# A change to a kernel

A Trainium2 kernel in raw Bass. Each change is traced through the code before it is run; then its result is given, and at the end why.

## The inputs

From the reference program:

~~~python
kernel_name = 'mk_conv_preact_d2_conv_nchw32_r2_8fecf5'
~~~

The reference program's inputs, by name, type and shape:

~~~text
x: float32 [8, 32, 192, 192]
L0_conv_w_off: float32 [64, 32, 3, 3]
L0_conv_b_off: float32 [64]
L0_conv_w_dcn: float32 [32, 32, 3, 3]
L0_conv_b_dcn: float32 [32]
L1_conv_w1: float32 [32, 64]
L1_conv_b1: float32 [64]
L1_conv_w2: float32 [64, 288]
L1_conv_b2: float32 [288]
~~~

## The kernel

This version passes the check below. Parts that the changes do not touch are left out, as marked.

~~~python
from contextlib import ExitStack
import numpy as np
import concourse.bass as bass
from concourse import mybir
F32 = mybir.dt.float32
BF16 = mybir.dt.bfloat16
U16 = mybir.dt.uint16
ALU = mybir.AluOpType
ACT = mybir.ActivationFunctionType
P = 128
C = 32
G = P // C
B, H, W = 8, 192, 192
HW = H * W
WP = W + 2
NB = 4
CHUNKS = H // (G * NB)
TOTAL = B * CHUNKS
# ... lines 19 to 26 left out
XS, SS, YS, HS = 3, 3, 17, 4
ABOVE, MID, BELOW = 0, 1, 2
BANK = 512
Q = 2
CQ = C // Q
PAIRS = W // 2
PW = PAIRS + 2
# ... lines 34 to 40 stand in the diff
K_ALL = P + CQ + TAPS + 1
M_LOC, V_LOC, M_REL, V_SQ, M_SQ, DEV, DEV_SQ, V_ALL, V_EPS, D_STD = (
    slice(i, i + 1) for i in range(10))
C_XM, C_XV, C_OB, C_DB, C_YM, C_HID, C_TAP, C_WB = 0, 1, 2, 4, 6, 8, 9, 9 + TAPS
BANDS = [(g, o) for o in range(2) for g in range(G) if 0 <= g - o <= 2]
LOADED = 16 * 10
X_STEPS, Y_STEPS = 9, 10
LERPS = 7
# ... lines 49 to 51 left out
def s_dmas(n):
    return 2 + (n % CHUNKS % SS == 0) + 2 * (n % CHUNKS == CHUNKS - 1)
def r_dmas(n):
    return 1
def h_dmas(n):
    return 3 if n % CHUNKS == CHUNKS - 1 or n % YS == YS - 1 else 2
def ring(n, slots, dmas):
    return 16 * sum(dmas(m) for m in range(n % slots, n + 1, slots))
EDGES = 4
def y_rows(b):
    return sum(2 + (CHUNKS * m % YS > (CHUNKS * m + CHUNKS - 1) % YS) for m in range(b))
def pads_set(n):
    b, j = divmod(n, CHUNKS)
    return PADDED * b + (min(j, 2) + 1 if j < CHUNKS - 1 else PADDED)
def small_order():
    order = [("xm", 0), ("xv", 0), ("ob", 0)]
    for b in range(B + 1):
        if b:
            order += [("ym", b - 1), ("hid", b - 1), ("tap", b - 1), ("wb", b - 1)]
# ... lines 71 to 73 left out
SMALL = small_order()
def block_kernel(nc, x, planes, w_off, b_off, w_dcn, b_dcn, w1, b1, w2, b2, consts, xr, w_edge, out):
    with ExitStack() as ctx:
        def sb(name, shape, dt=F32):
            return ctx.enter_context(nc.sbuf_tensor(name, shape, dt))
        def sem(name):
            return ctx.enter_context(nc.semaphore(name))
        xv = [sb(f"xv{s}", [P, 3, NB, WP]) for s in range(XS)]
        nb = [sb(f"nb{s}", [P, 3, NB, W]) for s in range(2)]
# ... lines 83 to 88 left out
        yr = sb("yr", [P, YS * NB, Q, PW])
        yh = sb("yh", [P, HS * NB, Q, PW])
        yf = sb("yf", [P, 2, Q, PW])
        ypad = [sb(f"ypad{s}", [P, Q, PW]) for s in range(2)]
# ... lines 93 to 128 left out
        mvy = sb("mvy", [P, 2])
# ... lines 130 to 135 left out
        tapr = sb("tapr", [P, TAPS])
        tap = sb("tap", [P, TAPS])
        ob = [sb(f"ob{s}", [P, 2]) for s in range(2)]
        db = [sb(f"db{s}", [P, Q]) for s in range(2)]
        wb = sb("wb", [P, Q])
        z = ctx.enter_context(nc.psum_tensor("z", [P, 2, 2, BANK], F32))
        dc = ctx.enter_context(nc.psum_tensor("dc", [P, Q, BANK], F32))
        dw = ctx.enter_context(nc.psum_tensor("dw", [P, BANK], F32))
        sm = ctx.enter_context(nc.psum_tensor("sm", [P, BANK], F32))
# ... lines 145 to 147 left out
        first_sum = sem("first_sum")
        x_in = [sem(f"x_in{s}") for s in range(XS)]
        st_in = [sem(f"st_in{s}") for s in range(2)]
        r_in = [sem(f"r_in{s}") for s in range(YS)]
# ... lines 152 to 157 stand in the diff
        piv = sem("piv")
        centred = sem("centred")
        bo_half = sem("bo_half")
        st_used = sem("st_used")
        x_row = sem("x_row")
# ... lines 163 to 167 left out
        z_read = sem("z_read")
# ... lines 169 to 175 left out
        y_done = sem("y_done")
        y_sq = sem("y_sq")
        dw_mm = sem("dw_mm")
        o_done = sem("o_done")
        small = sem("small")
        small_rd = sem("small_rd")
# ... lines 182 to 195 left out
        def wait(eng, s, value):
            if value > 0:
                eng.wait_ge(s, value)
        def first_tile(t, i):
            return t[:].rearrange("p k q w -> p (k q w)")[:, SW * i:SW * (i + 1)]
        def s_at(n):
# ... lines 202 to 213 stand in the diff
                b, j = divmod(n, CHUNKS)
                k = j * NB
                wait(sp, x_free, n - XS + 1)
                v, done = xv[n % XS], x_in[n % XS]
                for view in range(3):
                    line, k0, k1 = P * k + C * (view - 1), 0, NB
                    if j == 0 and view == ABOVE:
                        sp.dma_start(v[C:P, view, 0, 1:W + 1], lines[b, 0:P - C, :]).then_inc(done, 16)
                        k0 = 1
                    if j == CHUNKS - 1 and view == BELOW:
                        sp.dma_start(v[0:P - C, view, NB - 1, 1:W + 1],
                                     lines[b, H * C - P + C:H * C, :]).then_inc(done, 16)
                        k1 = NB - 1
                    sp.dma_start(v[:, view, k0:k1, 1:W + 1],
                                 blocks_of(b, line + P * k0, k1 - k0)).then_inc(done, 16)
            def st_load(b, i):
                wait(sp, st_used, b * STILES + i - 1)
                if b == 1 and i == 0:
                    sp.wait_ge(first_sum, STILES)
                sp.dma_start(st[i % 2][:], planes[b, i]).then_inc(st_in[i % 2], 16)
            def residual(n):
                b, j = divmod(n, CHUNKS)
                k = y_at(n)
                wait(sp, dw_mm, Q * (n - YS + 1))
                if n >= YS:
                    sp.wait_ge(y_sh[(n - YS) % HS], ring(n - YS, HS, h_dmas))
                sp.dma_start(yr[:, k:k + NB], xr[b, j]).then_inc(r_in[n % YS], 16)
            def s_shift(n):
                b, j = divmod(n, CHUNKS)
                k, done = s_at(n), s_sh[n % SS]
                sp.wait_ge(sampled, n + 1)
                sp.wait_ge(s_pads, SS * b + min(j + 1, SS))
                wait(sp, dcn_mm, 2 * (n - 2))
                lo, hi = slice(0, P // 2), slice(P // 2, P)
                sp.dma_start(sh[lo, k:k + NB, :], sr[hi, k:k + NB, :]).then_inc(done, 16)
                if j == 0:
                    sp.dma_start(se[hi, b % 2, :], sr[lo, k, :]).then_inc(se_in[b % 2], 16)
                    sp.dma_start(fe[2 * C:3 * C, b % 2, :], sr[0:C, k, :]).then_inc(done, 16)
                    sp.dma_start(sh[hi, k:k + NB - 1, :], sr[lo, k + 1:k + NB, :]).then_inc(done, 16)
                elif k == 0:
                    sp.dma_start(sh[hi, SS * NB - 1, :], sr[lo, 0, :]).then_inc(done, 16)
                    sp.dma_start(sh[hi, 0:NB - 1, :], sr[lo, 1:NB, :]).then_inc(done, 16)
                else:
                    sp.dma_start(sh[hi, k - 1:k + NB - 1, :], sr[lo, k:k + NB, :]).then_inc(done, 16)
                if j == CHUNKS - 1:
                    sp.wait_ge(se_in[b % 2], 16 * (b // 2 + 1))
                    sp.dma_start(sh[hi, k + NB - 1, :], se[hi, b % 2, :]).then_inc(done, 16)
# ... lines 261 to 283 stand in the diff
                sp.dma_start(out[b, :, NB * j:NB * j + NB], ot[n % 2][:]).then_inc(o_out[n % 2], 16)
            for i in range(STILES):
# ... lines 286 to 306 stand in the diff
        def _(pe):
            halves = (slice(0, 2 * C), slice(2 * C, P))
            def conv(acc, weights, whole, moved):
                for kx in range(3):
                    for m, view in zip(halves, (whole, moved)):
                        last = nc.tensor.matmul(acc[m], weights[:, kx, :], view[:, :, kx:kx + W],
                                                start=kx == 0, stop=kx == 2)
                return last
            def offsets(n, i):
                b, j = divmod(n, CHUNKS)
                v = xv[n % XS]
                if i == 0:
                    pe.wait_ge(x_in[n % XS], ring(n, XS, x_dmas))
                    pe.wait_ge(pads, pads_set(n))
                    if j == 0:
                        pe.wait_ge(wo_ok, b + 1)
                wait(pe, z_read, 2 * (n - 1) + i + 1)
                for h in range(2):
                    k = slice(HALF * h, HALF * h + HALF)
                    last = conv(z[:, i, h, 0:HALF * W], wos[b % 2][:, i], v[:, ABOVE, k, :], v[:, BELOW, k, :])
                last.then_inc(off_mm, 1)
            def deform(n, q):
                b, j = divmod(n, CHUNKS)
                k = s_at(n)
                if q == 0:
                    if j == 0:
                        pe.wait_ge(wd_ok, b + 1)
                    pe.wait_ge(s_sh[n % SS], ring(n, SS, s_dmas))
                    if j < CHUNKS - 1:
                        pe.wait_ge(s_sh[(n + 1) % SS], ring(n + 1, SS, s_dmas))
# ... lines 337 to 339 left out
                wait(pe, y_done, Q * (n - 1) + q + 1)
                weights = wds[b % 2]
                whole, moved = sr[:, k:k + NB], sh[:, k:k + NB]
                for kx in range(3):
                    for r, view in enumerate((whole, moved)):
                        for h in range(2):
# ... lines 346 to 349 left out
                            last = nc.tensor.matmul(dc[m, q, 0:NB * PAIRS], weights[:, kx, q], view[:, :, cols],
                                                    start=first, stop=final)
                if j == CHUNKS - 1:
                    n3 = (NB - 1) * PAIRS
                    for kx in range(3):
                        for h in range(2):
                            m = slice(C * (2 + h), C * (2 + h) + C)
                            last = nc.tensor.matmul(dc[m, q, n3:n3 + PAIRS], wde[:, kx, q],
                                                    fe[:, b % 2, kx + h:kx + h + W - 1:2], start=False, stop=kx == 2)
                last.then_inc(dcn_mm, 1)
            def depthwise(n, q):
                b, j = divmod(n, CHUNKS)
# ... lines 362 to 379 stand in the diff
            def small_turn(what, b):
                wait(pe, small_rd, SMALL[what, b])
            def average(what, b, col, src):
                small_turn(what, b)
                nc.tensor.matmul(sm[:, col:col + src.shape[1]], kc[:, K_AVG], src, start=True, stop=True)\
# ... lines 385 to 388 left out
            def x_var(b):
                pe.wait_ge(x_step, X_STEPS * b + 7)
                average("xv", b, C_XV, xn[:, V_ALL])
            def x_biases(b):
# ... lines 393 to 395 left out
                for i in range(2):
                    for m in halves:
                        nc.tensor.matmul(sm[m, C_OB + i:C_OB + i + 1], wo_sum[:, i], mean, start=True, stop=True)
                for q in range(Q):
                    for g in range(G):
                        last = nc.tensor.matmul(sm[C * g:C * g + C, C_DB + q:C_DB + q + 1], wd_sum[:, q], mean,
                                                start=True, stop=True)
                last.then_inc(small, 1)
            def y_means(b):
                pe.wait_ge(y_tot, b + 1)
                average("ym", b, C_YM, yn[:, 0:2])
            def hidden(b):
                pe.wait_ge(y_step, Y_STEPS * b + 7)
                small_turn("hid", b)
                for q in range(Q):
                    last = nc.tensor.matmul(sm[:, C_HID:C_HID + 1], w1r[:, q], pooled[:, q:q + 1],
                                            start=q == 0, stop=q == Q - 1)
                last.then_inc(small, 1)
            def taps(b):
                small_turn("tap", b)
                for t in range(TAPS // 2):
                    last = nc.tensor.matmul(sm[:, C_TAP + t:C_TAP + TAPS:TAPS // 2], w2r[:, t, :], hid[:],
                                            start=True, stop=True)
                last.then_inc(small, 1)
            def y_bias(b):
                pe.wait_ge(wy_ok, b + 1)
                small_turn("wb", b)
                for q in range(Q):
                    for t in range(2):
                        for m in halves:
                            last = nc.tensor.matmul(sm[m, C_WB + q:C_WB + q + 1], wy[b % 2][:, q, t], my_neg[:],
                                                    start=t == 0, stop=t == 1)
                last.then_inc(small, 1)
            pe.wait_ge(loaded, LOADED)
# ... lines 430 to 456 stand in the diff
                        x_mean(b + 1)
                    if o == 10:
# ... lines 459 to 464 stand in the diff
                b, j = divmod(n, CHUNKS)
                s = n % 2
                d = (du, dv)[i][s]
                act.wait_ge(off_mm, 2 * n + i + 1)
                wait(act, sampled, n - 1)
                nc.scalar.activation(d[:].rearrange("p (h k) w -> p h (k w)", h=2),
                                     z[:, i, :, 0:HALF * W], ACT.Tanh, bias=ob[b % 2][:, i:i + 1], scale=0.5)\
                    .then_inc(z_read, 1)
                act.wait_ge(z_read, 2 * n + i + 1)
            def side(n, i):
                s = n % 2
                nc.scalar.activation((mu, mv)[i][s][:], (du, dv)[i][s][:], ACT.Relu, scale=-1.0)\
                    .then_inc(prepped, 1)
                if i == 1 and n % CHUNKS in (0, CHUNKS - 1):
                    mirror_row(n)
            def size(n, i):
                d = (du, dv)[i][n % 2]
                nc.scalar.activation(d[:], d[:], ACT.Abs, scale=0.5).then_inc(prepped, 1)
            def sides(n):
                s, v = n % 2, xv[n % XS]
                act.wait_ge(x_in[n % XS], ring(n, XS, x_dmas))
                act.wait_ge(pads, pads_set(n))
                wait(act, sampled, n - 1)
                nc.scalar.activation(nb[s][:, :, :, 1:W], v[:, :, :, 1:W], ACT.Copy)
                nc.scalar.activation(nb[s][:, :, :, 0:1], v[:, :, :, 2:3], ACT.Copy).then_inc(sided, 1)
            def mirror_row(n):
# ... lines 491 to 493 left out
                kw = dict(func=ACT.Identity, bias=half[q]) if top else dict(func=ACT.Copy)
                nc.scalar.activation(out=mv[n % 2][q, k, :], in_=zero[q, 0:W], **kw).then_inc(mirror, 1)
            def finish(n, h):
                act.wait_ge(dw_mm, 2 * n + h + 1)
                if h == 0:
                    wait(act, o_out[n % 2], 16 * (n // 2))
                nc.scalar.activation(ot[n % 2][:, :, h], dw_bank(n, h).rearrange("p (k w) -> p k w", w=OW),
                                     ACT.Identity, bias=wb[:, h:h + 1]).then_inc(o_done, 1)
# ... lines 502 to 511 left out
            def y_square(n):
                b, j = divmod(n, CHUNKS)
                k = y_at(n)
                act.wait_ge(y_done, Q * (n + 1))
                wait(act, y_sq, n)
                nc.scalar.activation(junk[:].rearrange("p (k q w) -> p k q w", q=Q, w=PAIRS),
                                     yr[:, k:k + NB, :, 1:PAIRS + 1], ACT.Square, bias=nmx[b % 2][:], accum_out=ys2[b % 2][:, j:j + 1])\
                    .then_inc(y_sq, 1)
# ... lines 520 to 526 left out
            def y_totals(b):
                act.wait_ge(y_sq, (b + 1) * CHUNKS)
                sums = ys1[b % 2]
                nc.scalar.activation(yj[:, 0:Q], sums[:], ACT.Identity, scale=1.0 / CNT, accum_out=yn[:, 0:1])
                for q in range(Q):
                    nc.scalar.activation(yj[:, Q + q], sums[:, q], ACT.Identity, scale=Q / CNT,
                                         accum_out=ymq[:, q:q + 1])
                nc.scalar.activation(ys2[b % 2][:], ys2[b % 2][:], ACT.Identity, scale=1.0 / CNT,
                                     accum_out=yn[:, 1:2]).then_inc(y_tot, 1)
            def read(what, b, dst, src, func=ACT.Identity, **kw):
                act.wait_ge(small, SMALL[what, b] + 1)
                nc.scalar.activation(dst, src, func, **kw).then_inc(small_rd, 1)
            def hidden_read(b):
                act.wait_ge(small, SMALL["hid", b] + 1)
                for half_of, m in enumerate((slice(0, HID), slice(HID, P))):
                    last = nc.scalar.activation(hid[m, half_of:half_of + 1], sm[m, C_HID:C_HID + 1], ACT.Relu,
                                                bias=b1c[m], scale=1.0 / (2 * G))
                last.then_inc(small_rd, 1)
            def off_bias(b):
                act.wait_ge(small, SMALL["ob", b] + 1)
                nc.scalar.activation(ob[b % 2][:, 0:1], sm[:, C_OB:C_OB + 1], ACT.Identity, bias=bo[:, 0:1],
                                     scale=0.5)
                nc.scalar.activation(ob[b % 2][:, 1:2], sm[:, C_OB + 1:C_OB + 2], ACT.Identity,
                                     bias=bo[:, 1:2], scale=0.5)
                for q in range(Q):
                    last = nc.scalar.activation(db[b % 2][:, q:q + 1], sm[:, C_DB + q:C_DB + q + 1], ACT.Identity,
                                                bias=bd[:, q:q + 1])
                last.then_inc(small_rd, 1)
                act.wait_ge(small_rd, SMALL["ob", b] + 1)
            act.wait_ge(piv, 1)
            for i in range(STILES):
                act.wait_ge(first_in[i], 16)
                wait(act, st_used, i - 1)
                nc.scalar.activation(first_tile(yh, i % 2), first_tile(yr, i), ACT.Square, bias=npiv[:],
# ... lines 561 to 563 left out
            act.wait_ge(loaded, LOADED)
            nc.scalar.activation(bo[:], bo[:], ACT.Copy, scale=0.5).then_inc(bo_half, 1)
            act.wait_ge(bo_half, 1)
            read("xm", 0, mx[0][:], sm[:, C_XM:C_XM + 1])
# ... lines 568 to 619 stand in the diff
                m3 = mu[s][:].bitcast(U16).unsqueeze(1).to_broadcast([P, 3, NB, W])
                nc.vector.copy_predicated(q[:, :, :, 1:W - 1], m3[:, :, :, 1:W - 1],
                                          v[:, :, :, 3:W + 1]).then_inc(lerp, 1)
                m1 = mv[s][:].bitcast(U16)
                dve.wait_ge(prepped, 4 * n + 3)
                if j in (0, CHUNKS - 1):
                    dve.wait_ge(mirror, 2 * b + 1 + (j > 0))
# ... lines 627 to 632 stand in the diff
                nc.vector.tensor_tensor(two, two, own, ALU.subtract).then_inc(lerp, 1)
                dve.wait_ge(lerp, at + 4)
                dve.wait_ge(prepped, 4 * n + 4)
                nc.vector.tensor_tensor(two, two, u2, ALU.mult).then_inc(lerp, 1)
                dve.wait_ge(lerp, at + 5)
# ... lines 638 to 640 left out
                dve.wait_ge(lerp, at + 6)
                nc.vector.tensor_tensor(q[:, ABOVE], q[:, ABOVE], dv[s][:], ALU.mult).then_inc(lerp, 1)
                wait(dve, dcn_mm, 2 * (n - 2))
                if n >= SS:
                    dve.wait_ge(s_sh[n % SS], ring(n - SS, SS, s_dmas))
                dve.wait_ge(lerp, at + 7)
                nc.vector.tensor_tensor(sr[:, k:k + NB, 1:W + 1], q[:, ABOVE], q[:, MID], ALU.add)\
                    .then_inc(sampled, 1)
            def evacuate(n):
                b, j = divmod(n, CHUNKS)
                k = y_at(n)
                dve.wait_ge(r_in[n % YS], ring(n, YS, r_dmas))
                if j == 0:
                    dve.wait_ge(small_rd, SMALL["ob", b] + 1)
                for q in range(Q):
                    y = yr[:, k:k + NB, q, 1:PAIRS + 1]
                    dve.wait_ge(dcn_mm, Q * n + q + 1)
                    nc.vector.scalar_tensor_tensor(
                        out=y, in0=dc[:, q, 0:NB * PAIRS].rearrange("p (k w) -> p k w", w=PAIRS),
                        scalar=db[b % 2][:, q:q + 1], in1=y, op0=ALU.add, op1=ALU.add,
                        accum_out=ys1[b % 2][:, q, j:j + 1]).then_inc(y_done, 1)
            dve.wait_ge(cleared, 3)
            dve.wait_ge(piv, 1)
            for i in range(STILES):
                dve.wait_ge(first_in[i], 16)
                wait(dve, first_sum, i)
                nc.vector.scalar_tensor_tensor(
# ... lines 668 to 678 stand in the diff
            def pivot(b):
                src = yr[:, 0, 0, 0:1] if b == 0 else st[0][:, 0:1]
                if b == 0:
                    pool.wait_ge(first_in[0], 16)
# ... lines 683 to 685 left out
            def x_norm_mean(b):
                at = b * X_STEPS
# ... lines 688 to 690 left out
                pool.wait_ge(x_step, at + 2)
                tt(xn[:, V_LOC], xn[:, V_SQ], xn[:, M_SQ], ALU.subtract).then_inc(x_step, 1)
            def x_norm_var(b):
                at = b * X_STEPS
                pool.wait_ge(small_rd, SMALL["xm", b] + 1)
                ts(nmx[b % 2][:], mx[b % 2][:], -1.0, None, ALU.mult).then_inc(x_step, 1)
                pool.wait_ge(x_step, at + 4)
                tt(xn[:, DEV], xn[:, M_LOC], nmx[b % 2][:], ALU.add).then_inc(x_step, 1)
                pool.wait_ge(x_step, at + 5)
                tt(xn[:, DEV_SQ], xn[:, DEV], xn[:, DEV], ALU.mult).then_inc(x_step, 1)
                pool.wait_ge(x_step, at + 6)
                tt(xn[:, V_ALL], xn[:, DEV_SQ], xn[:, V_LOC], ALU.add).then_inc(x_step, 1)
            def x_weights(b):
                at = b * X_STEPS
                pool.wait_ge(small_rd, SMALL["xv", b] + 1)
                ts(xn[:, V_EPS], vx[:], EPS, None, ALU.add).then_inc(x_step, 1)
                pool.wait_ge(x_step, at + 8)
                tt(rx[:], xn[:, V_EPS], half[:], ALU.pow).then_inc(x_step, 1)
                pool.wait_ge(x_step, at + 9)
# ... lines 710 to 717 left out
            def edge_weights(b):
                wait(pool, dcn_mm, Q * CHUNKS * b)
# ... lines 720 to 722 left out
            def set_pads(n):
                b, j = divmod(n, CHUNKS)
                v, m = xv[n % XS], mx[b % 2]
                wait(pool, off_mm, 2 * (n - XS + 1))
                if j in (0, CHUNKS - 1):
                    wait(pool, x_free, n - XS + 1)
# ... lines 729 to 732 left out
                    q, view, k = (slice(0, C), ABOVE, 0) if j == 0 else (slice(P - C, P), BELOW, NB - 1)
                    ts(v[q, view, k, 1:W + 1], zero[q, 0:W], m[q], None, ALU.add).then_inc(x_row, 1)
# ... lines 735 to 742 left out
            def set_s_pads(n):
                b = n // CHUNKS
                k = s_at(n)
                wait(pool, dcn_mm, 2 * (n - SS + 1))
                ts(sr[:, k:k + NB, 0:WP:WP - 1], zero[:, 0:2 * NB].rearrange("p (k e) -> p k e", e=2),
                   mx[b % 2][:], None, ALU.add).then_inc(s_pads, 1)
            def set_edges(b):
# ... lines 750 to 752 left out
                for at, q in enumerate((slice(0, C), slice(P - C, P))):
                    ts(fe[q, b % 2, :], zero[q, 0:WP], mx[b % 2][q], None, ALU.add).then_inc(h_pads, 1)
                    pool.wait_ge(h_pads, 2 * b + at + 1)
            def y_norm(b):
                at = b * Y_STEPS
                pool.wait_ge(small_rd, SMALL["ym", b] + 1)
                tt(yn[:, M_REL], mvy[:, 0:1], nmx[b % 2][:], ALU.add).then_inc(y_step, 1)
                pool.wait_ge(y_step, at + 1)
                tt(yn[:, M_SQ], yn[:, M_REL], yn[:, M_REL], ALU.mult).then_inc(y_step, 1)
                pool.wait_ge(y_step, at + 2)
                tt(yn[:, V_ALL], mvy[:, 1:2], yn[:, M_SQ], ALU.subtract).then_inc(y_step, 1)
                pool.wait_ge(y_step, at + 3)
                ts(yn[:, V_EPS], yn[:, V_ALL], EPS, None, ALU.add).then_inc(y_step, 1)
                pool.wait_ge(y_step, at + 4)
                tt(ry[:], yn[:, V_EPS], half[:], ALU.pow).then_inc(y_step, 1)
                tt(pooled[:], ymq[:], mvy[:, 0:1].to_broadcast([P, Q]), ALU.subtract).then_inc(y_step, 1)
                pool.wait_ge(y_step, at + 6)
                ts(pooled[:], pooled[:], ry[:], None, ALU.mult).then_inc(y_step, 1)
                ts(my_neg[:], mvy[:, 0:1], -1.0, None, ALU.mult)
            def set_y_pads(b):
                first, last = CHUNKS * b, CHUNKS * b + CHUNKS - 1
                runs = [(y_at(first), y_at(last) + NB)]
                if y_at(last) < y_at(first):
                    runs = [(y_at(first), YS * NB), (0, y_at(last) + NB)]
                for k0, k1 in runs:
                    ts(yr[:, k0:k1, :, 0:PW:PW - 1].rearrange("p k q e -> p (k q) e"),
                       zero[:, 0:2 * Q * (k1 - k0)].rearrange("p (k e) -> p k e", e=2),
                       mvy[:, 0:1], None, ALU.add).then_inc(y_row, 1)
                wait(pool, e_in, 16 * EDGES * (b - 1))
                ts(ypad[b % 2][:].rearrange("p q w -> p (q w)"), zero[:, 0:Q * PW], mvy[:, 0:1], None,
# ... lines 783 to 795 stand in the diff
                tt(tap[:], tapr[:], b2r[:], ALU.add).then_inc(y_step, 1)
                pool.wait_ge(y_step, at + 8)
                ts(tap[:], tap[:], ry[:], None, ALU.mult).then_inc(y_step, 1)
                pool.wait_ge(y_step, at + 9)
                tt(tap[:], tap[:], kc[:, K_CEN], ALU.add).then_inc(y_step, 1)
                pool.wait_ge(y_step, at + 10)
                if b >= 2:
                    pool.wait_ge(dw_mm, 2 * CHUNKS * (b - 1))
                tt(wy[b % 2][:].rearrange("p q t (s c) -> p (q t s) c", c=CQ),
                   kc[:, K_EYE].unsqueeze(1).to_broadcast([P, TAPS, CQ]),
                   tap[:].unsqueeze(2).to_broadcast([P, TAPS, CQ]), ALU.mult).then_inc(wy_ok, 1)
# ... lines 807 to 818 left out
            tt(wo_sum[:], wo_sum[:], wo[:, :, 2], ALU.add).then_inc(w_sums, 1)
            tt(wd_sum[:], wd_sum[:], wd[:, 2], ALU.add).then_inc(w_sums, 1)
            pool.wait_ge(w_sums, 4)
            x_norm_mean(0)
# ... lines 823 to 859 stand in the diff
    for h in range(2):
        image[..., h] = got[:, :, 1 - h, ..., h:h + PAIRS].transpose(0, 3, 5, 4, 1, 2, 6)
    return np.roll(image.reshape(B, C, H, W), 2, axis=2)
def kernel(x, L0_conv_w_off, L0_conv_b_off, L0_conv_w_dcn, L0_conv_b_dcn, L1_conv_w1, L1_conv_b1,
# ... lines 864 to 867 left out
    pc = p % CQ
    pr, ph, po = p // (2 * C), p // C % 2, p // CQ % 2
    order = np.arange(C).reshape(CQ, Q).T.reshape(C)
# ... lines 871 to 873 left out
    consts[:, K_EYE] = pc[:, None] == np.arange(CQ)[None, :]
    asc = np.ascontiguousarray
    def bands(taps):
        full = np.zeros((G, *taps.shape[1:-1], 2, C), taps.dtype)
        for g, o in BANDS:
            full[g, ..., o, :] = taps[g - o]
        return full.reshape(P, *taps.shape[2:-1], 2 * C)
    chan_w2 = asc(L1_conv_w2).reshape(HID, C, 3, 3)
    chan_b2 = asc(L1_conv_b2).reshape(C, 3, 3)
    w2 = np.zeros((2, HID, TAPS // 2, P), chan_w2.dtype)
    b2 = np.zeros((P, TAPS), chan_b2.dtype)
    for at, (q, t, h, o) in enumerate(np.ndindex(Q, 2, 2, 2)):
        ky, kx = 2 * pr + po - o, 2 * t + ph - h
        on = (ky >= 0) & (ky <= 2) & (kx >= 0) & (kx <= 2)
        c = Q * pc + q
        w2[q, :, at % (TAPS // 2), on] = chan_w2[:, c[on], ky[on], kx[on]].T
# ... lines 890 to 923 left out
~~~

## The check

Each version is built for the chip and then run in the instruction-level simulator with its race detector on. The run must end, and the outputs must be finite and agree with the reference within bounds. A version can fail by a data race, a semaphore race, a deadlock, NaN or inf, wrong values, a read of memory that it has not written, or a refusal by the build. The simulator fills memory that was never written with NaN and refuses most reads of bytes that still belong to an earlier tile.

## Change 1, to the kernel above

~~~diff
--- before.py
+++ after.py
@@ -34,7 +34,8 @@
 OW = PAIRS + 1
 DCN_STEP = 3
 DW_STEP = 19
-STEPS = TOTAL + DW_STEP
+LAST = TOTAL - 1
+TAIL = TOTAL - DW_STEP
 TAPS = Q * 2 * 2 * 2
 K_AVG, K_EYE, K_CEN = slice(0, P), slice(P, P + CQ), slice(P + CQ, P + CQ + TAPS)
 K_SIGN = slice(P + CQ + TAPS, P + CQ + TAPS + 1)
@@ -152,6 +153,7 @@
         s_sh = [sem(f"s_sh{s}") for s in range(SS)]
         se_in = [sem(f"se_in{s}") for s in range(2)]
         y_sh = [sem(f"y_sh{s}") for s in range(HS)]
+        y_end = sem("y_end")
         f_in = [sem(f"f_in{s}") for s in range(2)]
         e_in = sem("e_in")
         o_out = [sem(f"o_out{s}") for s in range(2)]
@@ -202,12 +204,15 @@
             return n % SS * NB
         def y_at(n):
             return n % YS * NB
-        def last_image(c):
-            return c >= TOTAL - CHUNKS
         def h_at(n):
             return n % HS * NB
+        def late(n):
+            if n == LAST:
+                spare = nb[0][:].rearrange("p v k w -> p (v k w)")[:, 0:NB * Q * PW]
+                return spare.rearrange("p (k q w) -> p k q w", q=Q, w=PW)
+            return yh[:, h_at(n):h_at(n) + NB]
         def dw_bank(c, q):
-            return dc[:, q, 0:NB * OW] if last_image(c) else dw[:, 0:NB * OW]
+            return z[:, (c - TAIL) % 2, q, 0:NB * OW] if c >= TAIL else dw[:, 0:NB * OW]
         @block.sync
         def _(sp):
             def x_load(n):
@@ -261,23 +266,24 @@
                     sp.dma_start(fe[C:2 * C, b % 2, :], sr[P - C:P, k + NB - 1, :]).then_inc(done, 16)
             def y_shift(n):
                 b, j = divmod(n, CHUNKS)
-                k, h, done = y_at(n), h_at(n), y_sh[n % HS]
+                k, to, done = y_at(n), late(n), y_end if n == LAST else y_sh[n % HS]
                 lo, hi = slice(0, P // 2), slice(P // 2, P)
                 if j == 0:
                     sp.wait_ge(y_row, y_rows(b + 1))
                     wait(sp, e_in, EDGES * 16 * (b - 1))
                     sp.dma_start(yf[hi, b % 2], yr[lo, k]).then_inc(f_in[b % 2], 16)
-                wait(sp, dw_mm, Q * (n - HS + 1))
-                sp.dma_start(yh[lo, h:h + NB], yr[hi, k:k + NB]).then_inc(done, 16)
+                if n != LAST:
+                    wait(sp, dw_mm, Q * (n - HS + 1))
+                sp.dma_start(to[lo], yr[hi, k:k + NB]).then_inc(done, 16)
                 if j == CHUNKS - 1:
                     sp.wait_ge(f_in[b % 2], 16 * (b // 2 + 1))
-                    sp.dma_start(yh[hi, h:h + NB - 1], yr[lo, k + 1:k + NB]).then_inc(done, 16)
-                    sp.dma_start(yh[hi, h + NB - 1], yf[hi, b % 2]).then_inc(done, 16)
+                    sp.dma_start(to[hi, 0:NB - 1], yr[lo, k + 1:k + NB]).then_inc(done, 16)
+                    sp.dma_start(to[hi, NB - 1], yf[hi, b % 2]).then_inc(done, 16)
                 elif n % YS == YS - 1:
-                    sp.dma_start(yh[hi, h:h + NB - 1], yr[lo, k + 1:k + NB]).then_inc(done, 16)
-                    sp.dma_start(yh[hi, h + NB - 1], yr[lo, 0]).then_inc(done, 16)
+                    sp.dma_start(to[hi, 0:NB - 1], yr[lo, k + 1:k + NB]).then_inc(done, 16)
+                    sp.dma_start(to[hi, NB - 1], yr[lo, 0]).then_inc(done, 16)
                 else:
-                    sp.dma_start(yh[hi, h:h + NB], yr[lo, k + 1:k + NB + 1]).then_inc(done, 16)
+                    sp.dma_start(to[hi], yr[lo, k + 1:k + NB + 1]).then_inc(done, 16)
             def store(n):
                 b, j = divmod(n, CHUNKS)
                 sp.wait_ge(o_done, 2 * (n + 1))
@@ -286,21 +292,40 @@
                 sp.dma_start(first_tile(yr, i), planes[0, i]).then_inc(first_in[i], 16)
             x_load(0)
             x_load(1)
-            for i in range(STEPS + 1):
+            for i in range(TOTAL):
                 b, o = divmod(i, CHUNKS)
                 if 0 <= i - DW_STEP - 1:
                     store(i - DW_STEP - 1)
                 for n in (i - DW_STEP + 1, i - DW_STEP + 2):
                     if 0 <= n < TOTAL and (n % CHUNKS == 0) == (n == i - DW_STEP + 1):
                         y_shift(n)
-                if 0 <= i - 1 < TOTAL:
+                if i:
                     s_shift(i - 1)
                 if i + 2 < TOTAL:
                     x_load(i + 2)
                 if b + 1 < B and o < STILES:
                     st_load(b + 1, o)
-                if 0 <= i - DCN_STEP < TOTAL:
+                if 0 <= i - DCN_STEP:
                     residual(i - DCN_STEP)
+            y_shift(TAIL + 2)
+            residual(LAST - 2)
+            store(TAIL - 1)
+            residual(LAST - 1)
+            y_shift(TAIL + 3)
+            store(TAIL)
+            s_shift(LAST)
+            residual(LAST)
+            for n in range(TAIL + 4, TOTAL - CHUNKS):
+                y_shift(n)
+                store(n - 3)
+            store(TOTAL - CHUNKS - 3)
+            y_shift(TOTAL - CHUNKS)
+            y_shift(LAST)
+            for n in range(TOTAL - CHUNKS + 1, LAST):
+                y_shift(n)
+                store(n - 3)
+            for n in range(LAST - 3, TOTAL):
+                store(n)
             for s in range(2):
                 sp.wait_ge(o_out[s], 16 * TOTAL // 2)
         @block.tensor
@@ -362,18 +387,21 @@
                 if q == 0:
                     if j == 0:
                         pe.wait_ge(wy_ok, b + 1)
-                    pe.wait_ge(y_sh[n % HS], ring(n, HS, h_dmas))
+                    if n == LAST:
+                        pe.wait_ge(y_end, 16 * h_dmas(n))
+                    else:
+                        pe.wait_ge(y_sh[n % HS], ring(n, HS, h_dmas))
                     if j == CHUNKS - 1:
                         pe.wait_ge(e_in, 16 * EDGES * (b + 1))
-                if last_image(n):
-                    if n == TOTAL - CHUNKS:
-                        pe.wait_ge(y_done, Q * TOTAL)
-                    pe.wait_ge(o_done, Q * n + q - 1)
+                if n < TAIL:
+                    wait(pe, o_done, Q * n + q)
+                elif n < TAIL + 2:
+                    pe.wait_ge(z_read, 2 * LAST + n - TAIL + 1)
                 else:
-                    wait(pe, o_done, Q * n + q)
-                acc, k, h = dw_bank(n, q), y_at(n), h_at(n)
+                    pe.wait_ge(o_done, Q * (n - 2) + q + 1)
+                acc, k = dw_bank(n, q), y_at(n)
                 for t in range(2):
-                    for m, view in zip(halves, (yr[:, k:k + NB, q], yh[:, h:h + NB, q])):
+                    for m, view in zip(halves, (yr[:, k:k + NB, q], late(n)[:, :, q])):
                         last = nc.tensor.matmul(acc[m], wy[b % 2][:, q, t], view[:, :, t:t + OW],
                                                 start=t == 0, stop=t == 1)
                 last.then_inc(dw_mm, 1)
@@ -430,27 +458,26 @@
             x_mean(0)
             x_var(0)
             x_biases(0)
-            for i in range(STEPS):
+            for i in range(TOTAL):
                 b, o = divmod(i, CHUNKS)
                 c, d = i - DW_STEP, i - DCN_STEP
-                if 0 < b <= B and o == 7:
+                if b and o == 7:
                     y_bias(b - 1)
                 if c >= 0:
                     depthwise(c, 0)
-                if i < TOTAL:
-                    offsets(i, 0)
-                    offsets(i, 1)
+                offsets(i, 0)
+                offsets(i, 1)
                 if c >= 0:
                     depthwise(c, 1)
-                if 0 <= d < TOTAL:
+                if d >= 0:
                     deform(d, 0)
-                if 0 < b <= B and o == 5:
+                if b and o == 5:
                     taps(b - 1)
-                if 0 <= d < TOTAL:
+                if d >= 0:
                     deform(d, 1)
-                if 0 < b <= B and o == 3:
+                if b and o == 3:
                     y_means(b - 1)
-                if 0 < b <= B and o == 4:
+                if b and o == 4:
                     hidden(b - 1)
                 if b + 1 < B:
                     if o == 9:
@@ -459,6 +486,28 @@
                         x_var(b + 1)
                     if o == 11:
                         x_biases(b + 1)
+            def depthwise_both(n):
+                for q in range(Q):
+                    depthwise(n, q)
+            def deform_both(n):
+                for q in range(Q):
+                    deform(n, q)
+            depthwise_both(TAIL)
+            deform_both(LAST - 2)
+            depthwise_both(TAIL + 1)
+            depthwise_both(TAIL + 2)
+            deform_both(LAST - 1)
+            deform_both(LAST)
+            depthwise_both(TAIL + 3)
+            y_means(B - 1)
+            depthwise_both(TAIL + 4)
+            hidden(B - 1)
+            depthwise_both(TAIL + 5)
+            taps(B - 1)
+            depthwise_both(TAIL + 6)
+            y_bias(B - 1)
+            for n in range(TOTAL - CHUNKS, TOTAL):
+                depthwise_both(n)
         @block.scalar
         def _(act):
             def offset(n, i):
@@ -568,52 +617,72 @@
             read("xv", 0, vx[:], sm[:, C_XV:C_XV + 1])
             off_bias(0)
             sides(0)
-            for i in range(STEPS):
+            for i in range(TOTAL):
                 b, o = divmod(i, CHUNKS)
                 c, e = i - DW_STEP, i - DCN_STEP - 1
                 if b + 1 < B and 0 < o <= STILES:
                     x_sums(b + 1, o - 1)
                     if o == STILES:
                         x_totals(b + 1)
-                if 0 < b <= B and o == 4:
+                if b and o == 4:
                     read("ym", b - 1, mvy[:], sm[:, C_YM:C_YM + 2])
-                if 0 < b <= B and o == 5:
+                if b and o == 5:
                     hidden_read(b - 1)
-                if 0 < b <= B and o == 6:
+                if b and o == 6:
                     read("tap", b - 1, tapr[:], sm[:, C_TAP:C_TAP + TAPS])
                 if b + 1 < B and o == 10:
                     read("xm", b + 1, mx[(b + 1) % 2][:], sm[:, C_XM:C_XM + 1])
                 if b + 1 < B and o == 11:
                     read("xv", b + 1, vx[:], sm[:, C_XV:C_XV + 1])
-                if 0 < b < B and o == 0:
+                if b and o == 0:
                     off_bias(b)
-                if 0 < b <= B and o == 7:
+                if b and o == 7:
                     wait(act, o_done, Q * CHUNKS * (b - 1))
                     read("wb", b - 1, wb[:], sm[:, C_WB:C_WB + Q], bias=mvy[:, 0:1])
                     act.wait_ge(small_rd, SMALL["wb", b - 1] + 1)
                 if c >= 0:
                     finish(c, 0)
-                if i < TOTAL:
-                    offset(i, 0)
-                    side(i, 0)
-                if 0 <= e < TOTAL:
+                offset(i, 0)
+                side(i, 0)
+                if e >= 0:
                     y_square(e)
-                if 0 < b <= B and o == 3:
+                if b and o == 3:
                     y_totals(b - 1)
-                if i < TOTAL:
-                    size(i, 0)
-                    offset(i, 1)
-                    side(i, 1)
-                    size(i, 1)
+                size(i, 0)
+                offset(i, 1)
+                side(i, 1)
+                size(i, 1)
                 if c >= 0:
                     finish(c, 1)
                 if i + 1 < TOTAL:
                     sides(i + 1)
+            def finish_both(n):
+                for q in range(Q):
+                    finish(n, q)
+            y_square(LAST - 3)
+            finish_both(TAIL)
+            y_square(LAST - 2)
+            finish_both(TAIL + 1)
+            finish_both(TAIL + 2)
+            y_square(LAST - 1)
+            y_square(LAST)
+            y_totals(B - 1)
+            finish_both(TAIL + 3)
+            read("ym", B - 1, mvy[:], sm[:, C_YM:C_YM + 2])
+            finish_both(TAIL + 4)
+            hidden_read(B - 1)
+            finish_both(TAIL + 5)
+            read("tap", B - 1, tapr[:], sm[:, C_TAP:C_TAP + TAPS])
+            finish_both(TAIL + 6)
+            read("wb", B - 1, wb[:], sm[:, C_WB:C_WB + Q], bias=mvy[:, 0:1])
+            act.wait_ge(small_rd, SMALL["wb", B - 1] + 1)
+            for n in range(TOTAL - CHUNKS, TOTAL):
+                finish_both(n)
         @block.vector
         def _(dve):
-            def sample(n):
-                b, j = divmod(n, CHUNKS)
-                s, v, q, k = n % 2, xv[n % XS], nb[n % 2], s_at(n)
+            def select(n):
+                b, j = divmod(n, CHUNKS)
+                s, v, q = n % 2, xv[n % XS], nb[n % 2]
                 at = n * LERPS
                 dve.wait_ge(sided, n + 1)
                 dve.wait_ge(prepped, 4 * n + 1)
@@ -627,6 +696,9 @@
                 dve.wait_ge(lerp, at + 1)
                 nc.vector.copy_predicated(v[:, ABOVE, :, 1:W + 1], m1, v[:, BELOW, :, 1:W + 1]).then_inc(lerp, 1)
                 nc.vector.copy_predicated(q[:, ABOVE], m1, q[:, BELOW]).then_inc(lerp, 1)
+            def blend(n):
+                s, v, q, k = n % 2, xv[n % XS], nb[n % 2], s_at(n)
+                at = n * LERPS
                 two, own = q[:, ABOVE:MID + 1], v[:, ABOVE:MID + 1, :, 1:W + 1]
                 u2 = du[s][:].unsqueeze(1).to_broadcast([P, 2, NB, W])
                 dve.wait_ge(lerp, at + 3)
@@ -668,11 +740,16 @@
                     out=st[0][:], in0=first_tile(yr, i), scalar=npiv[:],
                     in1=zero[:, 0:1].to_broadcast([P, SW]), op0=ALU.add, op1=ALU.add,
                     accum_out=xs1[:, i:i + 1]).then_inc(first_sum, 1)
-            for i in range(STEPS):
-                if i < TOTAL:
-                    sample(i)
-                if 0 <= i - DCN_STEP < TOTAL:
+            for i in range(TOTAL - 1):
+                select(i)
+                blend(i)
+                if 0 <= i - DCN_STEP:
                     evacuate(i - DCN_STEP)
+            select(LAST)
+            evacuate(LAST - 3)
+            blend(LAST)
+            for n in range(LAST - 2, TOTAL):
+                evacuate(n)
         @block.gpsimd
         def _(pool):
             ts, tt = nc.gpsimd.tensor_scalar, nc.gpsimd.tensor_tensor
@@ -783,13 +860,16 @@
                    ALU.add).then_inc(y_row, 1)
             def set_y_edges(b):
                 n = CHUNKS * b + CHUNKS - 1
-                k, h = y_at(n) + NB - 1, h_at(n) + NB - 1
+                k, to = y_at(n) + NB - 1, late(n)
                 pool.wait_ge(y_row, y_rows(b + 1))
-                pool.wait_ge(y_sh[n % HS], ring(n, HS, h_dmas))
+                if n == LAST:
+                    pool.wait_ge(y_end, 16 * h_dmas(n))
+                else:
+                    pool.wait_ge(y_sh[n % HS], ring(n, HS, h_dmas))
                 for p0 in (P - 3 * CQ, P - CQ):
                     pool.dma_start(yr[p0:p0 + CQ, k], ypad[b % 2][p0:p0 + CQ]).then_inc(e_in, 16)
                 for p0 in (0, C):
-                    pool.dma_start(yh[p0:p0 + CQ, h], ypad[b % 2][p0:p0 + CQ]).then_inc(e_in, 16)
+                    pool.dma_start(to[p0:p0 + CQ, NB - 1], ypad[b % 2][p0:p0 + CQ]).then_inc(e_in, 16)
             def y_weights(b):
                 at = b * Y_STEPS
                 pool.wait_ge(small_rd, SMALL["tap", b] + 1)
@@ -823,37 +903,42 @@
             x_norm_var(0)
             x_weights(0)
             set_pads(0)
-            for i in range(STEPS):
+            for i in range(TOTAL):
                 b, o = divmod(i, CHUNKS)
-                if b < B and o == 0:
+                if o == 0:
                     if b == 0:
                         set_pads(i + 1)
                     set_pads(i + 2)
-                if b < B and o == 0:
+                if o == 0:
                     set_edges(b)
-                if b < B and o < SS:
+                if o < SS:
                     set_s_pads(i)
                 if b + 1 < B and o == 0:
                     pivot(b + 1)
-                if 0 < b <= B and o == 4:
+                if b and o == 4:
                     y_norm(b - 1)
                     set_y_pads(b - 1)
                 if b >= 2 and o == 5:
                     set_y_edges(b - 2)
-                if 0 < b <= B and o == 6:
+                if b and o == 6:
                     y_weights(b - 1)
-                if b < B and o == 6:
+                if o == 6:
                     edge_weights(b)
                 if b + 1 < B and o == 9:
                     x_norm_mean(b + 1)
                 if b + 1 < B and o == 10:
                     x_norm_var(b + 1)
-                if b < B and o == 10:
+                if o == 10:
                     set_pads(i + 1)
                 if b + 1 < B and o == 11:
                     set_pads(i + 1)
                     x_weights(b + 1)
                     set_pads(i + 2)
+            set_y_edges(B - 2)
+            y_norm(B - 1)
+            set_y_pads(B - 1)
+            y_weights(B - 1)
+            set_y_edges(B - 1)
 def finish_out(got):
     got = np.asarray(got).reshape(B, 2, 2, 2, CQ, BLOCKS, Q, OW)
     image = np.empty((B, CQ, Q, BLOCKS, 2, 2, PAIRS, 2), got.dtype)
~~~

### Trace

1. Hunks in order.
- Constants: `STEPS` goes; `LAST = 95`, `TAIL = 77` (CHUNKS = 12, TOTAL = 96).
- New semaphore `y_end`.
- `late(n)`: chunk 95's shifted rows go into `nb[0]`; `dw_bank` uses `z[:, (c-77)%2, q]` for c ≥ 77.
- `y_shift`: destination `late(n)`; for 95, `y_end` and no `dw_mm` wait.
- SP, PE, ACT, POOL loops stop at 96 trips, followed by hand-written tails.
- `depthwise`: new waits on `y_end`, `z_read`, `o_done`.
- DVE: `sample` splits into `select` and `blend`; tail reordered.
- `set_y_edges`: destination `late(n)`, wait `y_end`.

2. Coverage. SP loop: `y_shift` runs for n = i-17 (n%12 ≠ 0) and n = i-18 (n%12 = 0), ending at 78; the tail gives 79 to 83, 84, 95, 85 to 94. `store` ends at 75 in the loop; tail 76, 77, 78 to 80, 81, 82 to 91, 92 to 95. `residual` ends at 92, tail 93 to 95. `s_shift` ends at 94, tail 95. PE: `depthwise` to 76, tail 77 to 83, 84 to 95; `deform` to 92, tail 93 to 95. ACT: `y_square` to 91, tail 92 to 95; `finish` matches `depthwise`. DVE: `evacuate(i-3)` for i ≤ 94 ends at 91, then 92, 93 to 95. POOL: `set_y_edges(b-2)` ends at 5, tail 6, 7. Each chunk appears once.

3. Shapes. `nb[0]` holds 3·4·192 = 2304 floats per partition; the spare takes NB·Q·PW = 4·2·98 = 784, as [P, 4, 2, 98], the shape of a `yh` slot. `z[:, s, q, 0:388]` (NB·OW = 4·97) lies inside bank 2s+q; ACT reads PSUM legally. `y_end` receives three DMAs, and `16 * h_dmas(95)` = 48. `y_sh[3]` loses chunk 95; would a wait count it? `ring(95, …)` is replaced in both places, and `residual` asks at most `ring(78, …)`.

4. Are the `z` banks free for `depthwise(77)` and `(78)`? n = 77 waits `z_read ≥ 191`, raised by `offset(95, 0)`, which reads `z[:, 0]`, both banks. n = 78 waits 192, raised by `offset(95, 1)`. For n ≥ 79, `o_done ≥ 2(n-2)+q+1` is `finish(n-2, q)`, the previous reader of the same bank: n = 79, q = 0 needs 155, which is `finish(77, 0)`. `finish(n, h)` waits `dw_mm ≥ 2n+h+1`. The `dw` bank's last use, chunk 76, keeps the old wait. No bank is shared unordered.

5. Is `nb[0]` free when `y_shift(95)` writes it? Its last users are `sides(94)`, `select(94)`, `blend(94)`; chunk 95 uses `nb[1]`. SP runs `s_shift(94)` at i = 95 with `sp.wait_ge(sampled, 95)`, raised by the last instruction of `blend(94)`, which follows the `lerp` chain to `at + 7`. All 784 floats are written: `to[lo]` four rows, `to[hi, 0:3]`, `to[hi, 3]`. POOL overwrites edge rows after `y_end ≥ 48`, and PE waits `y_end ≥ 48` and `e_in ≥ 16·4·8 = 512`. Its source rows: `y_shift(84)` earlier waits `y_row ≥ y_rows(8)`, raised after `y_norm(7)`, `y_totals(7)`, `y_sq ≥ 96`, hence after `evacuate(95)`. `f_in[1] ≥ 64` counts b = 1, 3, 5, 7. Closed.

6. Does `e_in` now take increments from two images at once? `set_y_edges(6)` runs first in the POOL tail, target 448 for `depthwise(83)`. `set_y_edges(7)` adds 64 more after `y_end ≥ 48`. In `set_y_pads(7)`, `wait(pool, e_in, 16·4·6 = 384)` and in `y_shift(84)`, `wait(sp, e_in, 384)`: these were written for an order in which `set_y_edges(6)` came after `set_y_pads(7)` (o == 4, then o == 5). Now POOL issues `set_y_edges(6)`'s four DMAs before waiting 384, and SP waits 384 while they may be in flight. Can 384 be met by a mix of images 5 and 6? `set_y_edges(6)` waits `y_sh[3] ≥ ring(83)`; `y_shift(83)` waited `dw_mm ≥ 160`, after `depthwise(71)`, which waited `e_in ≥ 384`. So 384 was reached before those DMAs issue. Unambiguous.

7. The value 448: are image 7's DMAs issued only after it is reached? `depthwise(83)` waits `e_in ≥ 448`. `set_y_edges(7)` waits `y_row ≥ y_rows(8)` and `y_end ≥ 48`. Before, `y_shift(95)` waited `dw_mm ≥ 184`, after `depthwise(83)`; that wait is now skipped. The chain left: `y_shift(95)` follows `y_shift(84)`, which waits `dw_mm ≥ 2·81 = 162` (chunk 80), and `store(81)`, `o_done ≥ 164`. Neither includes chunk 83. POOL's own order: `y_weights(7)` precedes `set_y_edges(7)`, waits the "tap" read, and `dw_mm ≥ 2·12·6 = 144`. The tap read follows `taps(7)`, which PE issues after `depthwise_both(82)` and before `depthwise_both(83)`. POOL's only `e_in` wait in the tail is 384. So no printed wait puts 448 ahead of image 7's increments. The Trainium skill's page "DMA: Bandwidth & Descriptors" states that DMAs in flight on one semaphore can fill each other's count, and that completion is not ordered across DMAs on a queue. `depthwise(83)`'s wait at 448 can therefore be met by increments of image 7 while an image 6 edge write into `yr` or `yh` is outstanding. In time, image 6's DMAs are issued long before; in dependencies, nothing orders them.

8. Deadlock? PE's `depthwise(80)` needs `y_shift(80)`, which needs `dw_mm ≥ 154`; met. `residual(94)` needs `dw_mm ≥ 156` (chunk 77), PE's first tail item. `residual(95)` needs 158 (chunk 78), before `deform(94)`. `deform(94)` needs `s_shift(95)`, behind `store(77)`, which needs `finish(77)`, behind `y_square(92)` and `evacuate(92)`; `deform(92)` ran in the loop. `blend(95)` needs `dcn_mm ≥ 186` (chunk 92). POOL's `set_y_edges(6)` needs `y_shift(83)`: `dw_mm ≥ 160` (chunk 79) and `store(79)`, whose `finish(79)` needs `evacuate(93)` earlier. None needs `y_norm(7)`. `y_shift(84)` needs `set_y_pads(7)`, after the "ym" read, behind `finish(80)`; SP's `store(81)` needs `finish(81)`, which needs no POOL work. `hidden(7)` needs `y_norm(7)`, reachable. No cycle.

9. The removed `wait(act, o_done, …)` before the tail's "wb" read: `wb` is overwritten after `finish(83)` read it as bias on ACT. The read waits `small` from `y_bias(7)`, which PE issues after `depthwise(83)`, known only `o_done ≥ 164`. The loop's wait for b = 7 was 144 at i = 91, where the last finish was chunk 71: it covered all readers. In the tail, `finish(82)` and `finish(83)` read `wb` with no completion wait before the write; `o_done ≥ 168` is never awaited by ACT or PE beforehand. This is a write after read on one engine, which the loop guards explicitly. The Trainium skill states ACT's queue is strict FIFO and does not say that a later write waits for an earlier instruction's operand read.

10. Weighing. Two gaps stand. Step 7's semaphore ambiguity and step 9's unordered `wb` write. Step 9 occurs on every schedule: `finish(83, 1)` reads `wb[:, 1]` and the next ACT instruction writes it, with no wait between that covers the read, when `y_bias(7)` completes just after `depthwise(83)`. The `e_in` increments of image 7 follow `y_weights(7)` and `y_end`, close in time to `depthwise(83)`'s wait, and lack an ordering on every schedule too. The `wb` write must wait for `y_weights(7)`, `y_bias(7)`; `set_y_edges(7)` issues right after `y_weights(7)`, but PE usually passes 448 before it. The forecast is a data race on `wb`, with the semaphore race second.

Verdict before the run: it fails with a data race (chance of passing: 33 in 100).

### Result

The version failed with a semaphore race.

~~~text
SemaphoreRace: Pool (I-15110) increments semaphore 145:e_in from 448 to 464 and is not ordered after PE (I-8664)'s wait for it >= 448, which can be met by Pool (I-15077) (incremented it to 400), Pool (I-15078) (incremented it to 416), Pool (I-15079) (incremented it to 432), Pool (I-15080) (incremented it to 448) and also by Pool (I-15078) (incremented it to 416), Pool (I-15079) (incremented it to 432), Pool (I-15080) (incremented it to 448) and this update: on hardware the wait may pass after either.
~~~

## Trying a fix

Step 7 found this: `set_y_edges(7)` raises `e_in` from 448 to 464, unordered after `depthwise(83)`'s wait for 448. PE raises `dw_mm` to 168 only past that wait, so Pool must wait for `Q * CHUNKS * b` there, restoring the order that `y_shift(95)`'s skipped wait gave.

~~~diff
--- before.py
+++ after.py
@@ -864,4 +864,5 @@
                 pool.wait_ge(y_row, y_rows(b + 1))
                 if n == LAST:
+                    pool.wait_ge(dw_mm, Q * CHUNKS * b)
                     pool.wait_ge(y_end, 16 * h_dmas(n))
                 else:
~~~

All four late increments now follow `depthwise(83)`'s wait. No cycle forms: `depthwise(83)` needs only `set_y_edges(6)` and `y_shift(83)`, and `y_weights(7)` still runs before the new wait. The remaining risk is step 9's `wb` overwrite. `size` likewise overwrites `du` and `dv` after `side` reads them on ACT with no completion wait between, and that passed, so `wb` should too. Other late waits could still hide a fault. Chance of passing: 86 in 100.

The patched version failed with a data race.

~~~text
RaceCondition: Single-core race (core 0)
WRITE(wb) without proper synchronization with prior op READ(wb) which is Activation instruction #1303, but this WRITE is only synchronized with Activation instructions through #1302.
Prior Instruction I-11665 : ACT Activation wait:S[o_out1]>=656 out=[dt.float32@ot1_set:[[776, 128], [194, 4], [1, 97]]] in=[dt.float32@z_set:[[2048, 128], [1, 388]], dt.float32@wb_set:[[2, 128], [1, 1]], 1, 0] func=ActivationFunctionType.Identity  update:S[o_done]++1
Current Instruction I-11669 : ACT Activation wait:S[small]>=56 out=[dt.float32@wb_set:[[2, 128], [1, 2]]] in=[dt.float32@sm_set+25:[[512, 128], [1, 2]], dt.float32@mvy_set:[[2, 128], [1, 1]], 1, 0] func=ActivationFunctionType.Identity  update:S[small_rd]++1
~~~

### A second try, on top of the first

The `e_in` race is gone; a fault it hid now shows, the `wb` overwrite of step 9, which the first try wrongly judged safe. Prior instruction I-11665 waits `o_out1` for 656 = 16 * 41, so it is `finish(83, 0)`, ACT #1303. The current one, I-11669, is the tail's "wb" read. ACT is ordered only through #1302, evidently the "tap" read, whose `small_rd` increment PE awaits before `y_bias(7)`. PE's own `o_done` waits reach 164 by `depthwise(83, 1)`, so neither `finish(83, 0)` nor `finish(83, 1)` is known complete. The loop guards this write with `wait(act, o_done, Q * CHUNKS * (b - 1))`; the tail dropped it. The repair must cover all readers through chunk 83: 2 * 84 = 168, or `Q * (TOTAL - CHUNKS)`. A wait on ACT directly before the write covers both.

~~~diff
--- before.py
+++ after.py
@@ -675,4 +675,5 @@
             read("tap", B - 1, tapr[:], sm[:, C_TAP:C_TAP + TAPS])
             finish_both(TAIL + 6)
+            act.wait_ge(o_done, Q * (TOTAL - CHUNKS))
             read("wb", B - 1, wb[:], sm[:, C_WB:C_WB + Q], bias=mvy[:, 0:1])
             act.wait_ge(small_rd, SMALL["wb", B - 1] + 1)
~~~

`finish(83, 1)` raises `o_done` to 168 and stands earlier on ACT, so the wait is satisfiable and orders both `wb` reads before the write. Only ACT increments `o_done`, so no mixed count arises. The tail's write of `mvy` stays covered by the loop's `small_rd` wait after the previous "wb" read. Another fault could still hide later in the tail, around `nb[0]`, `yr` or the `z` banks, but their traced chains hold. Chance of passing: 88 in 100.

The patched version passed the check.

The run confirms both waits together; it was not run on a chip. The first try's run had already shown the `e_in` message gone. Both faults are cured, and `y_shift(95)` stays early. Image 7's edge DMAs give up overlap with chunk 83; a Pool wait for `e_in` at 448 would also order them. The first try's "needs only" is false: `depthwise(83)` also awaits `o_done`, 163 and 164. Its "so `wb` should too" was refuted.

## Why change 1 failed

An increment that could help meet a wait races when it is ordered neither after that wait nor after the increments counted. Before the change, `y_shift(95)` waited `dw_mm ≥ 184`. The Trainium skill's page "DMA: Bandwidth & Descriptors" gives the chip side: a chip could pass the count with an image 6 edge row unwritten. The second fault: the check wanted the overwrite of `wb` ordered after the bias reads of `finish(83)`, although both are on ACT. Queue order alone did not satisfy it there, while the in-place overwrite in `size` passed without such a wait.

The trace in hindsight. Step 7 found the first fault. Step 10 ranked it second on timing: "PE usually passes 448 before it". It assumed that the race needs the increments to arrive before the wait passes. The message objects to the missing ordering alone, which step 10 itself granted "on every schedule too".

The printed code also gave image 7's DMAs a short path. `set_y_edges(B - 1)` directly follows `y_weights(B - 1)` on POOL and then needs `y_row`, raised by POOL's own `set_y_pads(7)`, and `y_end`. The `wb` write still needs `y_bias(7)` on PE and stands behind `finish_both(TAIL + 6)` on ACT.

Step 9's gap was real: the run of the first try reported it once the semaphore race was gone. Step 9 drew it too wide, though. `finish(82)` is ordered before the write through the later "tap" read and its `small_rd` count; the readers left open are those of `finish(83)`. The patched version closes both gaps.

To carry over. When a change drops a wait from a tail path, check every cumulative DMA semaphore downstream: each later batch of increments must be ordered, by waits and program order, after the earlier wait on that count, or after the increments which that wait counted. Check likewise every buffer that the dropped wait kept from being overwritten, on the same engine too. Likely timing does not close such a gap.
